# A change to a kernel

A Trainium2 kernel in raw Bass. Each change is traced through the code before it is run; then its result is given, and at the end why.

## The inputs

The reference program's inputs, by name, type and shape:

~~~text
x: float32 [8, 128, 512]
ctx_4096: float32 [8, 128, 512]
g_xattn: float32 [1]
g_ffn: float32 [1]
L0_xattn_Wq: float32 [1536, 512]
L0_xattn_Wk: float32 [384, 512]
L0_xattn_Wv: float32 [384, 512]
L0_xattn_Wo: float32 [512, 1536]
L0_ffn_gate_qweight: int32 [64, 1376]
L0_ffn_gate_scales: float32 [4, 1376]
L0_ffn_gate_qzeros: int32 [4, 172]
L0_ffn_gate_g_idx: int32 [512]
L0_ffn_up_qweight: int32 [64, 1376]
L0_ffn_up_scales: float32 [4, 1376]
L0_ffn_up_qzeros: int32 [4, 172]
L0_ffn_up_g_idx: int32 [512]
L0_ffn_down_qweight: int32 [172, 512]
L0_ffn_down_scales: float32 [10, 512]
L0_ffn_down_qzeros: int32 [10, 64]
L0_ffn_down_g_idx: int32 [1376]
~~~

## The kernel

This version passes the check below. Parts that the changes do not touch are left out, as marked.

~~~python
from contextlib import ExitStack
import concourse.bass as bass
from concourse import mybir
F32 = mybir.dt.float32
F32R = mybir.dt.float32r
I32 = mybir.dt.int32
ALU = mybir.AluOpType
ACT = mybir.ActivationFunctionType
AX = mybir.AxisListType
P = 128
BATCH, TOK, D = 8, 128, 512
HEADS, KV, HD = 16, 4, 96
GROUP = HEADS // KV
DC = D // P
PAIRS = BATCH // 2
QT = 3
TAIL = 32
INTER = 1376
NT = (INTER + P - 1) // P
LAST_N = INTER - (NT - 1) * P
SCALE = float(HD) ** -0.5
EPS = 1e-5
HIGH, LOW = 0, 1
PASSES = ((HIGH, HIGH), (HIGH, LOW), (LOW, HIGH))
PACK = 8
# ... lines 26 to 55 stand in the diff
        if last and 3 * i + k >= NT:
            continue
        rows = LAST_N if last and 3 * i + k == NT - 1 else P
# ... lines 59 to 64 stand in the diff
        def sem(name):
            return top.enter_context(nc.semaphore(name))
        def sbuf(stack, name, shape, dt=F32):
            return stack.enter_context(nc.sbuf_tensor(name, shape, dt))
# ... lines 69 to 74 stand in the diff
        ident = sbuf(top, "ident", [P, P])
        gates = sbuf(top, "gates", [P, 2])
        tgate = sbuf(top, "tgate", [P, 2])
# ... lines 78 to 82 left out
        att = ExitStack()
        wqT = sbuf(att, "wqT", [P, 2, DC, HEADS * HD], F32R)
        wkT = sbuf(att, "wkT", [P, 2, DC, KV * HD], F32R)
# ... lines 86 to 92 stand in the diff
        sums = sbuf(att, "sums", [P, 2, GROUP])
        rsums = sbuf(att, "rsums", [P, 2, GROUP])
# ... lines 95 to 108 stand in the diff
            wv_raw = sbuf(raw, "wv_raw", [P, QT, D])
            wo_raw = sbuf(raw, "wo_raw", [P, DC, KV * QT, P])
        qT = [sbuf(att, f"qT{n}", [P, 2, QT, 2 * TOK], F32R) for n in range(2)]
        q3T = [sbuf(att, f"q3T{n}", [P, 2, 2 * TOK], F32R) for n in range(2)]
        kT = sbuf(att, "kT", [P, 2, QT, 512], F32R)
        k3T = sbuf(att, "k3T", [P, 2, 512], F32R)
        v_sb = sbuf(att, "v_sb", [P, 2, 4, KV * HD], F32R)
        probs = sbuf(att, "probs", [P, 2, GROUP, 256])
        pT = sbuf(att, "pT", [P, 2, 2, 512], F32R)
# ... lines 118 to 134 left out
        x_in = sem("x_in")
        ln_stat = sem("ln_stat")
        ln_var = sem("ln_var")
        ln_rstd = sem("ln_rstd")
# ... lines 139 to 153 stand in the diff
        x1_in = [sem("x1_in0"), sem("x1_in1")]
        f_stat, f_mv, f_var, f_rstd, f_ln = (sem(n) for n in ("f_stat", "f_mv", "f_var", "f_rstd", "f_ln"))
        xt_full, xt_high, xt_low = sem("xt_full"), sem("xt_high"), sem("xt_low")
# ... lines 157 to 165 left out
        def _(sp):
# ... lines 167 to 171 left out
            for kv in range(KV):
                rows, dst = Wq[kv * GROUP * HD:(kv + 1) * GROUP * HD], wq_raw[:, kv * QT:(kv + 1) * QT]
                sp.dma_start(dst[0:HD], rows[0:QT * HD].rearrange("(j p) d -> p j d", p=HD)).then_inc(wq_in, 16)
                sp.dma_start(dst[HD:P], rows[QT * HD:].rearrange("(j p) d -> p j d", p=TAIL)).then_inc(wq_in, 16)
            for b in range(DC):
                cols = Wo[b * P:(b + 1) * P].rearrange("p (k c) -> p k c", k=KV)
                dst = wo_raw[:, b].rearrange("p (k j) e -> p k j e", k=KV)
                for kv in range(KV):
# ... lines 180 to 233 stand in the diff
                body(i, False)
            body(PAIRS - 1, True)
            sp.wait_ge(x1_out, PAIRS * 32)
            sp.wait_ge(w_out, 16 * (BLOCKS_PER_PAIR * PAIRS - 1))
# ... lines 238 to 270 left out
        def _(pool):
# ... lines 272 to 278 left out
            def ln_power(n):
                pool.wait_ge(ln_var, n)
                nc.gpsimd.tensor_tensor(out=rstd[:, 0:2], in0=veps[:, 0:2], in1=neg_half[:, 0:2], op=ALU.pow).then_inc(ln_rstd, 1)
            def carry():
                pool.sem_inc(passed_p, 1)
            def normalise(i, u):
                pool.wait_ge(recip, i * UNITS + (u + 1))
                carry()
                for h in range(GROUP):
                    op = nc.gpsimd.tensor_scalar(probs[:, u % 2, h], probs[:, u % 2, h], rsums[:, u % 2, h:h + 1], 1.0,
                                                 ALU.mult, ALU.mult)
# ... lines 290 to 325 stand in the diff
            for m in range(BATCH):
                pool.wait_ge(f_var, m + 1)
                nc.gpsimd.tensor_tensor(out=rstd[:, m % 2:m % 2 + 1], in0=veps[:, m % 2:m % 2 + 1],
                                        in1=neg_half[:, 0:1], op=ALU.pow).then_inc(f_rstd, 1)
        @block.scalar
        def _(act):
# ... lines 332 to 334 left out
            act.dma_start(gidx_i[:, 0:DC], gate[3].rearrange("(c p) -> p c", p=P), allow_slow_non_contiguous=True).then_inc(small_in, 16)
            act.dma_start(gidx_i[:, DC:2 * DC], up[3].rearrange("(c p) -> p c", p=P), allow_slow_non_contiguous=True).then_inc(small_in, 16)
            act.dma_start(gidx_i[:, 2 * DC:2 * DC + NT - 1],
                           down[3][0:(NT - 1) * P].rearrange("(c p) -> p c", p=P), allow_slow_non_contiguous=True).then_inc(small_in, 16)
# ... lines 339 to 368 stand in the diff
                    act.wait_ge(maxed, i * UNITS + (u + 1))
                    for h in range(GROUP):
# ... lines 371 to 398 stand in the diff
                for m in range(2):
                    nc.scalar.activation(wgu[:, HIGH, m, :, n * P:n * P + w], st_gu[:, n % 2, m, :, 0:w], ACT.Copy)
                nc.scalar.activation(wd[0:w, HIGH, n], st_d[0:w, n % 2], ACT.Copy).then_inc(w_high, 1)
            split_w(0)
            for m in range(BATCH):
                act.wait_ge(xt_full, m + 1)
                bank = ps_pt[:, m % 4] if m % 4 < 2 else ps_ring[:, m % 4 - 2]
# ... lines 406 to 408 left out
            for hf in range(2):
                for n in range(NT):
                    w, at = (P if n < NT - 1 else LAST_N), hf * NT + n
# ... lines 412 to 417 left out
                    act.wait_ge(h_done, at + 1)
                    if at >= 2:
                        act.wait_ge(down_done, at - 1)
                    nc.scalar.activation(hidden[0:w, at % 2, HIGH], silu[0:w, at % 2], ACT.Copy).then_inc(h_high, 1)
# ... lines 422 to 427 stand in the diff
                    nc.vector.bn_stats(bn[:, m], xin[:, m]).then_inc(ln_stat, 1)
                base = i_next * 5
# ... lines 430 to 435 left out
            def layer_norm_apply(i_next):
# ... lines 437 to 439 left out
                op.then_inc(ln_done, 1)
                nc.vector.memset(bn[:, 3], 0.0).then_inc(ln_stat, 1)
            def low(high_done, bank, dst, hi, cols=512, shape=None, scale=None):
                dve.wait_ge(ring_high, high_done)
# ... lines 444 to 454 stand in the diff
            layer_norm(0, 32)
            for job in range(2 * QT + HEADS * HD // P):
                dst, t = (wkT, job) if job < QT else (wvT, job - QT) if job < 2 * QT else (wqT, job - 2 * QT)
# ... lines 458 to 460 left out
            first = 2 * QT + HEADS * HD // P
            for t in range(KV * QT):
# ... lines 463 to 471 stand in the diff
            for cols, groups in ((slice(0, 2 * DC), GATE_GROUPS), (slice(2 * DC, 2 * DC + NT), DOWN_GROUPS)):
                nc.vector.tensor_scalar(gneg[:, cols], gidx[:, cols], 0.0, float(groups), ALU.is_lt, ALU.mult).then_inc(gi_chain, 1)
            dve.wait_ge(gi_chain, 4)
            nc.vector.tensor_tensor(gidx[:], gidx[:], gneg[:], ALU.add).then_inc(gi_chain, 1)
            dve.wait_ge(gi_chain, 5)
            for cols, groups in ((slice(0, 2 * DC), GATE_GROUPS), (slice(2 * DC, 2 * DC + NT), DOWN_GROUPS)):
                nc.vector.tensor_scalar(gidx[:, cols], gidx[:, cols], 0.0, float(groups - 1), ALU.max, ALU.min).then_inc(gi_chain, 1)
# ... lines 479 to 522 stand in the diff
                    dve.wait_ge(s_full, i * UNITS + (u + 1))
                    nc.vector.tensor_reduce(negmax[:, u % 2], ps_scores[:, u % 2].rearrange("p (h s) -> p h s", h=GROUP),
                                            AX.X, ALU.max, negate=True).then_inc(maxed, 1)
                def reciprocals(u):
                    dve.wait_ge(expd, i * UNITS + (u + 1))
                    nc.vector.reciprocal(rsums[:, u % 2], sums[:, u % 2]).then_inc(recip, 1)
                def attention_out(u):
# ... lines 530 to 579 stand in the diff
                for m in range(2):
                    nc.vector.tensor_tensor(wgu[:, LOW, m, :, n * P:n * P + w], st_gu[:, n % 2, m, :, 0:w],
# ... lines 582 to 584 left out
            def x2_low(m):
                dve.wait_ge(xt_high, m + 1)
                bank = ps_pt[:, m % 4] if m % 4 < 2 else ps_ring[:, m % 4 - 2]
                cols = slice(m * P, (m + 1) * P)
# ... lines 589 to 626 left out
        def _(pe):
            pe.wait_ge(const_ready, 2)
            def transpose_job(job, tiles):
                if job >= 2:
                    pe.wait_ge(ring_free, job - 1)
                for c, t in enumerate(tiles):
                    op = nc.tensor.transpose(ps_ring[:, job % 2, c * P:(c + 1) * P], t, ident[:])
                op.then_inc(ring_full, 1)
# ... lines 635 to 640 left out
            pe.wait_ge(wq_in, 32 * KV)
            for t in range(KV * QT):
                transpose_job(2 * QT + t, [wq_raw[:, t, c * P:(c + 1) * P] for c in range(DC)])
# ... lines 644 to 655 stand in the diff
                def product(dst, stationary, moving):
                    for c in range(DC):
# ... lines 658 to 661 left out
                def project(job):
                    bank = open_slot(job)
                    if job[0] == "K":
                        cols = slice(int(job[1]) * P, (int(job[1]) + 1) * P)
                        op = product(bank, lambda a, c: wkT[:, a, c, cols], lambda b, c: hT[:, b, c])
                    elif job[0] == "V":
                        m = int(job[1])
                        op = product(bank[:, 0:KV * HD], lambda a, c: hT[:, a, c, m], lambda b, c: wvT[:, b, c])
                    elif job[0] == "Q":
                        t = int(job[1]) * QT + int(job[3])
                        op = product(bank[:, 0:2 * TOK], lambda a, c: wqT[:, a, c, t * P:(t + 1) * P],
                                     lambda b, c: hT[:, b, c, 0:2])
                    else:
                        m = int(job[1])
                        if m == 0:
                            pe.wait_ge(ln_done, i + 2)
                            pe.wait_ge(x_in, i * 32 + 64)
                        for c in range(DC):
# ... lines 680 to 699 stand in the diff
                            op = nc.tensor.matmul(ps_scores[:, b, h * 256:(h + 1) * 256], stat, mov, start=(n == 0),
                                                  stop=(n == len(PASSES) - 1), skip_group_check=True)
                    op.then_inc(s_full, 1)
                def transpose_probs(u):
                    pe.wait_ge(normed, i * UNITS + (u + 1))
                    for t in range(2):
                        for h in range(GROUP):
                            op = nc.tensor.transpose(ps_pt[:, t, h * P:(h + 1) * P], probs[:, u % 2, h, t * P:(t + 1) * P], ident[:])
                        op.then_inc(pt_full, 1)
                def attend(u):
                    kv, b = u // 2, u % 2
                    bank = open_slot(f"O{u}")
                    if u == 0:
                        pe.wait_ge(ring_free, ring.done("V3"))
                    for t in range(2):
                        pe.wait_ge(pt_low, i * (2 * UNITS) + (2 * u + t + 1))
                        block_ = b if t == 0 else 2 + b
                        for n, (pa, pb) in enumerate(PASSES):
# ... lines 718 to 754 stand in the diff
                    pe.wait_ge(xt_low, m - 3)
                bank = ps_pt[:, m % 4] if m % 4 < 2 else ps_ring[:, m % 4 - 2]
# ... lines 757 to 759 left out
            def down_tile(hf, n):
                w, at = (P if n < NT - 1 else LAST_N), hf * NT + n
# ... lines 762 to 813 left out
~~~

## The check

Each version is built for the chip and then run in the instruction-level simulator with its race detector on. The run must end, and the outputs must be finite and agree with the reference within bounds. A version can fail by a data race, a semaphore race, a deadlock, NaN or inf, wrong values, a read of memory that it has not written, or a refusal by the build. The simulator fills memory that was never written with NaN and refuses most reads of bytes that still belong to an earlier tile.

## Change 1, to the kernel above

~~~diff
--- before.py
+++ after.py
@@ -26,30 +26,53 @@
 ZB = 2
 NB = INTER // ZB
 GATE_GROUPS, DOWN_GROUPS = D // P, INTER // P
-SPREAD = {0: ("Q2.0", "Q2.1"), 1: ("Q2.2",), 2: ("Q3.0", "Q3.1"), 3: ("Q3.2",), 4: ("H0", "H1"), 5: ("H2", "H3")}
 UNITS = 2 * KV
-def ring_jobs(last):
-    jobs = ["K0", "K1", "K2", "Q0.0", "Q0.1", "Q0.2", "V0", "V1", "V2", "V3", "Q1.0", "Q1.1", "Q1.2"]
-    for u in range(UNITS):
-        jobs += [j for j in SPREAD.get(u, ()) if not (last and j[0] == "H")] + [f"O{u}"]
-    return jobs
-PRO_SPLIT = 2 * QT + HEADS * HD // P + DC
-PRO_JOBS = PRO_SPLIT + HEADS * HD // P
-PAIR_JOBS = len(ring_jobs(False))
-PAIR_SPLIT = PAIR_JOBS - UNITS
+NEXT_HEAD = "H0 H1 H2 H3"
+NEXT_Q0 = "Q0.0 Q0.1 Q0.2"
+NEXT_K = "K0 K1 K2"
+PRO_STEPS = f"{NEXT_HEAD} {NEXT_Q0} {NEXT_K} S8 Q1.0 Q1.1 R8 Q1.2".split()
+def pair_steps(last):
+    head, q0, k, q1a, q1b = ("",) * 5 if last else (NEXT_HEAD, NEXT_Q0, NEXT_K, "S8 Q1.0 Q1.1 R8", "Q1.2")
+    ln, apply = ("", "") if last else ("L", "A")
+    return f"""
+        S1 V0 V1 R1 V2 V3
+        P0 S2 Q2.0 D0 R2 Q2.1 O0
+        P1 S3 Q2.2 D1 R3 Y0 {ln} O1
+        P2 S4 Q3.0 D2 R4 Y1 O2
+        P3 S5 Q3.1 Q3.2 D3 R5 Y2 {apply} O3
+        P4 S6 {head} D4 R6 Y3 O4
+        P5 S7 {q0} D5 R7 Y4 O5
+        P6 {k} D6 Y5 O6
+        P7 {q1a} Y6 O7 {q1b} Y7""".split()
+def ring_jobs(steps):
+    return [s for s in steps if s[0] in "VQHKOY"]
+W_SPLIT = 2 * QT + HEADS * HD // P
+W_JOBS = W_SPLIT + HEADS * HD // P
+PRO_JOBS = W_JOBS + len(ring_jobs(PRO_STEPS))
+PRO_SPLIT = W_SPLIT + len(ring_jobs(PRO_STEPS))
+PAIR_JOBS = len(ring_jobs(pair_steps(False)))
+PAIR_SPLIT = PAIR_JOBS - 2 * UNITS
+ATT_JOBS = PRO_JOBS + (PAIRS - 1) * PAIR_JOBS + len(ring_jobs(pair_steps(True)))
 class Ring:
-    def __init__(self, i, last):
-        self.jobs = ring_jobs(last)
-        self.split = [j for j in self.jobs if j[0] != "O"]
-        self.i = i
+    def __init__(self, i, steps):
+        self.jobs = ring_jobs(steps)
+        self.split = [j for j in self.jobs if j[0] not in "OY"]
+        self.steps = steps
+        if isinstance(i, int) and i < 0:
+            self.first, self.first_split = W_JOBS, W_SPLIT
+            self.before = self.first - 1
+        else:
+            self.first, self.first_split = i * PAIR_JOBS + PRO_JOBS, i * PAIR_SPLIT + PRO_SPLIT
+            self.before = self.first
     def bank(self, job):
         return self.jobs.index(job) % 2
     def done(self, job):
-        return self.i * PAIR_JOBS + (PRO_JOBS + self.jobs.index(job) + 1)
+        return self.first + (self.jobs.index(job) + 1)
     def slot(self, job):
-        return self.i * PAIR_JOBS + (PRO_JOBS + max(self.jobs.index(job) - 1, 0))
+        n = self.jobs.index(job)
+        return self.first + (n - 1) if n else self.before
     def high(self, job):
-        return self.i * PAIR_SPLIT + (PRO_SPLIT + self.split.index(job) + 1)
+        return self.first_split + (self.split.index(job) + 1)
 def dequant_blocks(i, last):
     out = [("gate", 0, i, P), ("gate", 1, i, P), ("up", 0, i, P), ("up", 1, i, P)]
     for k in range(3):
@@ -59,6 +82,8 @@
         out.append(("down", 0, i * 3 + k, rows))
     return out
 BLOCKS_PER_PAIR = 7
+ZROWS = GATE_GROUPS * ZB
+ZTAB = 2 * ZROWS + DOWN_GROUPS
 def build(nc, x, ctx, g_xattn, g_ffn, Wq, Wk, Wv, Wo, gate, up, down, out):
     quant = {"gate": gate, "up": up, "down": down}
     with ExitStack() as top:
@@ -69,6 +94,8 @@
         x1_scratch = nc.dram_tensor("x1_scratch", (BATCH, TOK, D), F32, kind="Internal").ap()
         wgu_scratch = nc.dram_tensor("wgu_scratch", (2, DC, P, INTER), F32, kind="Internal").ap()
         wd_scratch = nc.dram_tensor("wd_scratch", (NT * P, D), F32, kind="Internal").ap()
+        table_gu = nc.dram_tensor("table_gu", (2, GATE_GROUPS * ZB, 2, NB), F32, kind="Internal").ap()
+        table_d = nc.dram_tensor("table_d", (DOWN_GROUPS, 2, D), F32, kind="Internal").ap()
         ps_scores = top.enter_context(nc.psum_tensor("ps_scores", [P, 2, GROUP * 256], F32))
         ps_pt = top.enter_context(nc.psum_tensor("ps_pt", [P, 2, 512], F32))
         ps_ring = top.enter_context(nc.psum_tensor("ps_ring", [P, 2, 512], F32))
@@ -86,7 +113,7 @@
         wvT = sbuf(att, "wvT", [P, 2, DC, KV * HD], F32R)
         hT = sbuf(att, "hT", [P, 2, DC, 4, P], F32R)
         woT = sbuf(att, "woT", [P, KV * QT, D])
-        oT = sbuf(att, "oT", [P, KV * QT, 2 * TOK])
+        oT = sbuf(att, "oT", [P, 2, QT, TOK])
         xin = sbuf(att, "xin", [P, 4, D])
         xres = sbuf(att, "xres", [P, 2, D])
         negmax = sbuf(att, "negmax", [P, 2, GROUP])
@@ -95,14 +122,12 @@
         gidx_i = sbuf(att, "gidx_i", [P, 2 * DC + NT], I32)
         gidx = sbuf(att, "gidx", [P, 2 * DC + NT])
         gneg = sbuf(att, "gneg", [P, 2 * DC + NT])
-        idx = sbuf(att, "idx", [P, 1], I32)
+        idx = sbuf(att, "idx", [P, 2], I32)
         shift_row = sbuf(att, "shift_row", [P, 1], I32)
         shift_col = sbuf(att, "shift_col", [P, PACK], I32)
         rowno = sbuf(att, "rowno", [P, 1], I32)
-        dq_q = sbuf(att, "dq_q", [P, NB], I32)
-        dq_z = sbuf(att, "dq_z", [P, NB], I32)
-        dq_zraw = sbuf(att, "dq_zraw", [P, NB // PACK], I32)
-        dq_s = sbuf(att, "dq_s", [P, NB])
+        dq_q = sbuf(att, "dq_q", [P, 2, NB], I32)
+        dq_t = sbuf(att, "dq_t", [P, 2, 2 * NB])
         with ExitStack() as raw:
             wq_raw = sbuf(raw, "wq_raw", [P, KV * QT, D])
             wk_raw = sbuf(raw, "wk_raw", [P, QT, D])
@@ -139,15 +164,14 @@
         ln_done = sem("ln_done")
         tanh_done = sem("tanh_done")
         ring_full, ring_high, ring_free = sem("ring_full"), sem("ring_high"), sem("ring_free")
-        k3_in = sem("k3_in")
-        q3_in = [sem("q3_in0"), sem("q3_in1")]
         s_full, maxed, expd, recip, normed = (sem(n) for n in ("s_full", "maxed", "expd", "recip", "normed"))
         pt_full, pt_high, pt_low = sem("pt_full"), sem("pt_high"), sem("pt_low")
-        y_full, y_free = sem("y_full"), sem("y_free")
         xres_in, x1_out = sem("xres_in"), sem("x1_out")
         gi_chain = sem("gi_chain")
-        idx_ready, gathered, q_in, unpacked, w_ready, w_out, dq_chain = (
-            sem(n) for n in ("idx_ready", "gathered", "q_in", "unpacked", "w_ready", "w_out", "dq_chain"))
+        zraw_clear, zraw_in, table_out, z_chain = (sem(n) for n in ("zraw_clear", "zraw_in", "table_out", "z_chain"))
+        gathered, q_in = [sem("gathered0"), sem("gathered1")], [sem("q_in0"), sem("q_in1")]
+        idx_ready, unpacked, w_ready, w_out, dq_chain = (
+            sem(n) for n in ("idx_ready", "unpacked", "w_ready", "w_out", "dq_chain"))
         stage_in = [sem("stage_in0"), sem("stage_in1")]
         w_high, w_low = sem("w_high"), sem("w_low")
         passed_v, passed_p = sem("passed_v"), sem("passed_p")
@@ -180,54 +204,53 @@
                     sp.dma_start(dst[:, kv, :, 0:HD], cols[:, kv, 0:QT * HD].rearrange("p (j e) -> p j e", j=QT)).then_inc(wo_in, 16)
                     sp.dma_start(dst[:, kv, :, HD:P], cols[:, kv, QT * HD:].rearrange("p (j e) -> p j e", j=QT)).then_inc(wo_in, 16)
             sp.dma_start(xres[:], in_rows(x, 0)).then_inc(xres_in, 16)
+            sp.wait_ge(zraw_clear, 1)
+            for m, name in enumerate(("gate", "up")):
+                sp.dma_start(dq_q[m * ZROWS:(m + 1) * ZROWS, 0, 0:NB // PACK],
+                             quant[name][2].rearrange("g (b n) -> (g b) n", b=ZB)).then_inc(zraw_in, 16)
+                sp.dma_start(table_gu[m, :, 0, :], quant[name][1].rearrange("g (b n) -> (g b) n", b=ZB)).then_inc(table_out, 16)
+            sp.dma_start(dq_q[2 * ZROWS:2 * ZROWS + DOWN_GROUPS, 0, 0:D // PACK], down[2]).then_inc(zraw_in, 16)
+            sp.dma_start(table_d[:, 0, :], down[1]).then_inc(table_out, 16)
+            sp.wait_ge(z_chain, 2)
+            zeros = dq_t[:, 1]
+            for m in range(2):
+                sp.dma_start(table_gu[m, :, 1, :], zeros[m * ZROWS:(m + 1) * ZROWS, 0:NB]).then_inc(table_out, 16)
+            sp.dma_start(table_d[:, 1, :], zeros[2 * ZROWS:2 * ZROWS + DOWN_GROUPS, 0:D]).then_inc(table_out, 16)
             def raw_block(i, last, k):
                 name, cb, t, rows = dequant_blocks(i, last)[k]
                 qw = quant[name][0]
                 width, cols = (NB, INTER) if name != "down" else (D, D)
-                first = i * BLOCKS_PER_PAIR + k
-                if k > 0 or last:
-                    sp.wait_ge(w_out, first * 16)
+                if k >= 2:
+                    sp.wait_ge(w_out, i * (BLOCKS_PER_PAIR * 16) + (k - 1) * 16)
                 src = bass.AP(qw.tensor, t * (P // PACK * cols) + cb * NB, [[cols, rows // PACK], [0, PACK], [1, width]])
-                sp.dma_start(dq_q[0:rows, 0:width], src).then_inc(q_in, 16)
+                sp.dma_start(dq_q[0:rows, k % 2, 0:width], src).then_inc(q_in[k % 2], 16)
             def store_block(i, last, k):
                 name, cb, t, rows = dequant_blocks(i, last)[k]
                 sp.wait_ge(w_ready, i * BLOCKS_PER_PAIR + (k + 1))
                 if name == "down":
                     dst = wd_scratch[bass.ds(t * P, rows)]
-                    sp.dma_start(dst, dq_q[0:rows, 0:D].bitcast(F32)).then_inc(w_out, 16)
+                    sp.dma_start(dst, dq_q[0:rows, k % 2, 0:D].bitcast(F32)).then_inc(w_out, 16)
                 else:
                     dst = wgu_scratch[("gate", "up").index(name)].rearrange("c p n -> (c p) n")
-                    sp.dma_start(dst[bass.ds(t * P, P), cb * NB:(cb + 1) * NB], dq_q[:].bitcast(F32)).then_inc(w_out, 16)
+                    sp.dma_start(dst[bass.ds(t * P, P), cb * NB:(cb + 1) * NB], dq_q[:, k % 2].bitcast(F32)).then_inc(w_out, 16)
             def body(i, last):
-                ring = Ring(i, last)
+                ring = Ring(i, pair_steps(last))
                 blocks = len(dequant_blocks(i, last))
                 if not last:
-                    sp.wait_ge(ring_full, i * PAIR_JOBS + PRO_JOBS)
+                    sp.wait_ge(ring_full, ring.first)
                     sp.dma_start(xin[:, 0:2, :], in_rows(x, i + 1)).then_inc(x_in, 16)
                     sp.dma_start(xin[:, 2:4, :], in_rows(ctx, i + 1)).then_inc(x_in, 16)
-                def tails(dst, src, done, width):
-                    for j in range(QT):
-                        sp.dma_start(dst[TAIL * j:TAIL * (j + 1), :, 0:width].bitcast(F32), src[HD:P, :, j, 0:width].bitcast(F32)).then_inc(done, 16)
-                sp.wait_ge(ring_free, ring.done("K2"))
-                tails(k3T, kT, k3_in, 512)
-                sp.wait_ge(ring_free, ring.done("Q0.2"))
-                tails(q3T[0], qT[0], q3_in[0], 2 * TOK)
-                sp.wait_ge(ring_free, ring.done("Q1.2"))
-                tails(q3T[1], qT[1], q3_in[1], 2 * TOK)
                 raw_block(i, last, 0)
-                for u in range(UNITS):
-                    if u in (1, 3):
-                        kv = (u + 3) // 2
-                        sp.wait_ge(ring_free, ring.done(f"Q{kv}.2"))
-                        tails(q3T[kv % 2], qT[kv % 2], q3_in[kv % 2], 2 * TOK)
-                    if 1 <= u <= blocks:
-                        store_block(i, last, u - 1)
-                        if u < blocks:
-                            raw_block(i, last, u)
+                raw_block(i, last, 1)
+                for k in range(blocks):
+                    store_block(i, last, k)
+                    if k + 2 < blocks:
+                        raw_block(i, last, k + 2)
                 for b in range(2):
-                    sp.wait_ge(y_free, i * 2 + (b + 1))
+                    sp.wait_ge(ring_free, ring.done(f"Y{UNITS - 2 + b}"))
                     sp.dma_start(x1_scratch[bass.ds(i * 2 + b, 1)].rearrange("b p d -> (b p) d"), xres[:, b]).then_inc(x1_out, 16)
                 if not last:
+                    sp.wait_ge(w_out, i * (BLOCKS_PER_PAIR * 16) + BLOCKS_PER_PAIR * 16)
                     sp.wait_ge(x1_out, i * 32 + 32)
                     sp.dma_start(xres[:], in_rows(x, i + 1)).then_inc(xres_in, 16)
             with sp.Fori(0, PAIRS - 1, 1) as i:
@@ -290,36 +313,41 @@
                 op.then_inc(normed, 1)
             def gather(i, last, k):
                 name, cb, t, rows = dequant_blocks(i, last)[k]
-                _, scales, zeros, _ = quant[name]
-                width, split = (NB, ZB) if name != "down" else (D, 1)
+                width = NB if name != "down" else D
+                table = table_d if name == "down" else table_gu.rearrange("m g t n -> (m g) t n")
                 pool.wait_ge(idx_ready, i * BLOCKS_PER_PAIR + (k + 1))
-                if k > 0 or last:
-                    pool.wait_ge(w_ready, i * BLOCKS_PER_PAIR + k)
+                if k >= 2:
+                    pool.wait_ge(w_ready, i * BLOCKS_PER_PAIR + (k - 1))
                 carry()
-                at = bass.IndirectOffsetOnAxis(ap=idx[0:rows, 0:1], axis=0)
-                nc.gpsimd.indirect_dma_start(dq_s[0:rows, 0:width], None, scales.rearrange("g (b n) -> (g b) n", b=split), at).then_inc(gathered, 16)
-                nc.gpsimd.indirect_dma_start(dq_zraw[0:rows, 0:width // PACK], None, zeros.rearrange("g (b n) -> (g b) n", b=split), at).then_inc(gathered, 16)
+                at = bass.IndirectOffsetOnAxis(ap=idx[0:rows, k % 2:k % 2 + 1], axis=0)
+                nc.gpsimd.indirect_dma_start(dq_t[0:rows, k % 2, 0:2 * width], None, table.rearrange("g t n -> g (t n)"), at).then_inc(gathered[k % 2], 16)
             def rescale(i, last, k):
                 name, cb, t, rows = dequant_blocks(i, last)[k]
                 width = NB if name != "down" else D
                 pool.wait_ge(unpacked, i * BLOCKS_PER_PAIR + (k + 1))
-                w = dq_q[0:rows, 0:width].bitcast(F32)
-                nc.gpsimd.tensor_tensor(out=w, in0=w, in1=dq_s[0:rows, 0:width], op=ALU.mult).then_inc(w_ready, 1)
+                w = dq_q[0:rows, k % 2, 0:width].bitcast(F32)
+                nc.gpsimd.tensor_tensor(out=w, in0=w, in1=dq_t[0:rows, k % 2, 0:width], op=ALU.mult).then_inc(w_ready, 1)
             pool.wait_ge(const_ready, 3)
             ln_power(1)
+            pool.wait_ge(table_out, 16 * 6)
+            def follow(i, last, steps):
+                blocks = len(dequant_blocks(i, last))
+                for step in steps:
+                    n = int(step[1]) if step[1:] else 0
+                    if step[0] == "R":
+                        normalise(i, n)
+                    elif step[0] == "D" and n < blocks:
+                        if n + 1 < blocks:
+                            gather(i, last, n + 1)
+                        rescale(i, last, n)
+                    elif step == "L":
+                        ln_power(i + 2)
             def body(i, last):
-                blocks = len(dequant_blocks(i, last))
-                normalise(i, 0)
-                normalise(i, 1)
-                for u in range(UNITS):
-                    if u < blocks:
-                        gather(i, last, u)
-                    if u == 1 and not last:
-                        ln_power(i + 2)
-                    if u + 2 < UNITS:
-                        normalise(i, u + 2)
-                    if u < blocks:
-                        rescale(i, last, u)
+                gather(i, last, 0)
+                follow(i, last, pair_steps(last))
+                if not last:
+                    pool.wait_ge(w_ready, i * BLOCKS_PER_PAIR + BLOCKS_PER_PAIR)
+            follow(-1, False, PRO_STEPS)
             with pool.Fori(0, PAIRS - 1, 1) as i:
                 body(i, False)
             body(PAIRS - 1, True)
@@ -339,30 +367,33 @@
             act.dma_start(gidx_i[0:LAST_N, 2 * DC + NT - 1:], down[3][(NT - 1) * P:].rearrange("(c p) -> p c", c=1), allow_slow_non_contiguous=True).then_inc(small_in, 16)
             act.wait_ge(small_in, 96)
             nc.scalar.activation(tgate[:], gates[:], ACT.Tanh).then_inc(tanh_done, 1)
-            def high(job_done, bank, dst, cols=512, rows=P, shape=None, scale=1.0):
+            def high(job_done, bank, dst, cols=512, shape=None, scale=1.0):
                 act.wait_ge(ring_full, job_done)
-                src = ps_ring[0:rows, bank, 0:cols]
+                src = ps_ring[:, bank, 0:cols]
                 if shape:
                     src = src.rearrange(*shape[0], **shape[1])
+                if isinstance(dst, list):
+                    nc.scalar.activation(dst[1], src[HD:P], ACT.Copy, scale=scale)
+                    dst, src = dst[0], src[0:HD]
                 nc.scalar.activation(dst, src, ACT.Copy, scale=scale).then_inc(ring_high, 1)
             by_chunk = (("p (c n) -> p c n",), {"c": DC})
             for job in range(2 * QT + HEADS * HD // P):
                 dst, t = (wkT, job) if job < QT else (wvT, job - QT) if job < 2 * QT else (wqT, job - 2 * QT)
                 high(job + 1, job % 2, dst[:, HIGH, :, t * P:(t + 1) * P], shape=by_chunk)
-            for m in range(DC):
-                job = PRO_JOBS - DC + m
-                high(job + 1, job % 2, hT[:, HIGH, :, m, :], shape=by_chunk)
-            def body(i, last):
-                ring = Ring(i, last)
+            def follow(i, steps):
+                ring = Ring(i, steps)
                 def evacuate(job):
                     done, bank = ring.done(job), ring.bank(job)
                     if job[0] == "K":
-                        dst = kT[:, HIGH, int(job[1])].rearrange("p (b t s) -> p t b s", b=2, t=2)
-                        high(done, bank, dst, shape=(("p (t b s) -> p t b s",), {"b": 2, "t": 2}))
+                        j = int(job[1])
+                        high(done, bank, [kT[0:HD, HIGH, j].rearrange("p (b t s) -> p t b s", b=2, t=2),
+                                          k3T[TAIL * j:TAIL * (j + 1), HIGH].rearrange("p (b t s) -> p t b s", b=2, t=2)],
+                             shape=(("p (t b s) -> p t b s",), {"b": 2, "t": 2}))
                     elif job[0] == "V":
                         high(done, bank, v_sb[:, HIGH, int(job[1])], KV * HD)
                     elif job[0] == "Q":
-                        high(done, bank, qT[int(job[1]) % 2][:, HIGH, int(job[3])], 2 * TOK, scale=SCALE)
+                        g, j = int(job[1]) % 2, int(job[3])
+                        high(done, bank, [qT[g][0:HD, HIGH, j], q3T[g][TAIL * j:TAIL * (j + 1), HIGH]], 2 * TOK, scale=SCALE)
                     else:
                         high(done, bank, hT[:, HIGH, :, int(job[1]), :], shape=by_chunk)
                 def exponentials(u):
@@ -371,28 +402,22 @@
                         op = nc.scalar.activation(probs[:, u % 2, h], ps_scores[:, u % 2, h * 256:(h + 1) * 256], ACT.Exp,
                                                   bias=negmax[:, u % 2, h:h + 1], accum_out=sums[:, u % 2, h:h + 1])
                     op.then_inc(expd, 1)
-                for job in ("K0", "K1", "K2", "Q0.0", "Q0.1", "Q0.2"):
-                    evacuate(job)
-                exponentials(0)
-                evacuate("V0")
-                evacuate("V1")
-                exponentials(1)
-                for job in ("V2", "V3", "Q1.0", "Q1.1", "Q1.2"):
-                    evacuate(job)
-                for u in range(UNITS):
-                    for t in range(2):
-                        act.wait_ge(pt_full, i * (2 * UNITS) + (2 * u + t + 1))
-                        nc.scalar.activation(pT[:, HIGH, t], ps_pt[:, t], ACT.Copy).then_inc(pt_high, 1)
-                    if u + 2 < UNITS:
-                        exponentials(u + 2)
-                    for job in SPREAD.get(u, ()):
-                        if not (last and job[0] == "H"):
-                            evacuate(job)
+                for step in steps:
+                    if step in ring.split:
+                        evacuate(step)
+                    elif step[0] == "S":
+                        exponentials(int(step[1]))
+                    elif step[0] == "P":
+                        for t in range(2):
+                            act.wait_ge(pt_full, i * (2 * UNITS) + (2 * int(step[1]) + t + 1))
+                            nc.scalar.activation(pT[:, HIGH, t], ps_pt[:, t], ACT.Copy).then_inc(pt_high, 1)
+            def body(i, last):
+                follow(i, pair_steps(last))
+            follow(-1, PRO_STEPS)
             with act.Fori(0, PAIRS - 1, 1) as i:
                 body(i, False)
             body(PAIRS - 1, True)
-            act.wait_ge(y_full, 2 * PAIRS)
-            act.wait_ge(y_free, 2 * PAIRS)
+            act.wait_ge(ring_free, ATT_JOBS)
             def split_w(n):
                 w = P if n < NT - 1 else LAST_N
                 act.wait_ge(stage_in[n % 2], 48 * (n // 2 + 1))
@@ -422,6 +447,7 @@
         @block.vector
         def _(dve):
             nc.vector.memset(gidx_i[:], 0).then_inc(gi_chain, 1)
+            nc.vector.memset(dq_q[:, 0, 0:NB // PACK], 0).then_inc(zraw_clear, 1)
             def layer_norm(i_next, wait_in):
                 dve.wait_ge(x_in, wait_in)
                 for m in range(2):
@@ -444,11 +470,15 @@
                 src = ps_ring[:, bank, 0:cols]
                 if shape:
                     src = src.rearrange(*shape[0], **shape[1])
-                if scale is None:
-                    nc.vector.tensor_tensor(dst, src, hi.bitcast(F32), ALU.subtract).then_inc(ring_free, 1)
-                else:
-                    nc.vector.scalar_tensor_tensor(out=dst, in0=src, scalar=scale, in1=hi.bitcast(F32), op0=ALU.mult,
-                                                   op1=ALU.subtract).then_inc(ring_free, 1)
+                def rest(dst, src, hi):
+                    if scale is None:
+                        return nc.vector.tensor_tensor(dst, src, hi.bitcast(F32), ALU.subtract)
+                    return nc.vector.scalar_tensor_tensor(out=dst, in0=src, scalar=scale, in1=hi.bitcast(F32), op0=ALU.mult,
+                                                          op1=ALU.subtract)
+                if isinstance(dst, list):
+                    rest(dst[1], src[HD:P], hi[1])
+                    dst, hi, src = dst[0], hi[0], src[0:HD]
+                rest(dst, src, hi).then_inc(ring_free, 1)
             dve.wait_ge(const_ready, 5)
             nc.vector.tensor_scalar(shift_row[:], rowno[:], PACK - 1, 2, ALU.bitwise_and, ALU.logical_shift_left).then_inc(shifts_ready, 1)
             by_chunk = (("p (c n) -> p c n",), {"c": DC})
@@ -463,9 +493,6 @@
                 job = first + t
                 dve.wait_ge(ring_full, job + 1)
                 nc.vector.tensor_copy(woT[:, t], ps_ring[:, job % 2]).then_inc(ring_free, 1)
-            for m in range(DC):
-                job = PRO_JOBS - DC + m
-                low(first + m + 1, job % 2, hT[:, LOW, :, m, :], hT[:, HIGH, :, m, :], shape=by_chunk)
             dve.wait_ge(small_in, 96)
             nc.vector.tensor_copy(gidx[:], gidx_i[:]).then_inc(gi_chain, 1)
             dve.wait_ge(gi_chain, 2)
@@ -479,44 +506,52 @@
             dve.wait_ge(gi_chain, 7)
             dve.wait_ge(shifts_ready, 1)
             dve.wait_ge(tanh_done, 1)
+            dve.wait_ge(zraw_in, 48)
+            zeros = dq_t[0:ZTAB, 1, 0:NB].bitcast(I32)
+            nc.vector.tensor_tensor(zeros.rearrange("p (c j) -> p c j", j=PACK),
+                                    dq_q[0:ZTAB, 0, 0:NB // PACK].unsqueeze(2).to_broadcast([ZTAB, NB // PACK, PACK]),
+                                    shift_col[0:ZTAB].unsqueeze(1).to_broadcast([ZTAB, NB // PACK, PACK]),
+                                    ALU.logical_shift_right).then_inc(z_chain, 1)
+            dve.wait_ge(z_chain, 1)
+            nc.vector.tensor_scalar(zeros, zeros, PACK * 2 - 1, None, ALU.bitwise_and).then_inc(z_chain, 1)
             def indices(i, last, k):
                 name, cb, t, rows = dequant_blocks(i, last)[k]
                 col = {"gate": 0, "up": DC, "down": 2 * DC}[name] + t
                 split = ZB if name != "down" else 1
-                nc.vector.tensor_scalar(idx[:], gidx[:, bass.ds(col, 1)], float(split), float(cb), ALU.mult, ALU.add).then_inc(idx_ready, 1)
+                cb += ZROWS if name == "up" else 0
+                nc.vector.tensor_scalar(idx[:, k % 2:k % 2 + 1], gidx[:, bass.ds(col, 1)], float(split), float(cb), ALU.mult, ALU.add).then_inc(idx_ready, 1)
             def unpack(i, last, k):
                 name, cb, t, rows = dequant_blocks(i, last)[k]
                 width = NB if name != "down" else D
                 n = i * BLOCKS_PER_PAIR + (k + 1)
-                dve.wait_ge(gathered, n * 32)
-                z = dq_z[0:rows, 0:width]
-                nc.vector.tensor_tensor(z.rearrange("p (c j) -> p c j", j=PACK),
-                                        dq_zraw[0:rows, 0:width // PACK].unsqueeze(2).to_broadcast([rows, width // PACK, PACK]),
-                                        shift_col[0:rows].unsqueeze(1).to_broadcast([rows, width // PACK, PACK]),
-                                        ALU.logical_shift_right).then_inc(dq_chain, 1)
-                dve.wait_ge(q_in, n * 16)
-                q = dq_q[0:rows, 0:width]
+                transfers = i * (16 * ((BLOCKS_PER_PAIR + 1 - k % 2) // 2)) + 16 * (k // 2 + 1)
+                dve.wait_ge(q_in[k % 2], transfers)
+                q = dq_q[0:rows, k % 2, 0:width]
                 nc.vector.tensor_scalar(q, q, shift_row[0:rows, 0:1], PACK * 2 - 1, ALU.logical_shift_right,
                                         ALU.bitwise_and).then_inc(dq_chain, 1)
-                dve.wait_ge(dq_chain, i * (3 * BLOCKS_PER_PAIR) + (3 * k + 1))
-                nc.vector.tensor_scalar(z, z, PACK * 2 - 1, None, ALU.bitwise_and).then_inc(dq_chain, 1)
-                dve.wait_ge(dq_chain, i * (3 * BLOCKS_PER_PAIR) + (3 * k + 3))
-                nc.vector.scalar_tensor_tensor(out=q.bitcast(F32), in0=q, scalar=1.0, in1=z, op0=ALU.subtract,
+                dve.wait_ge(gathered[k % 2], transfers)
+                dve.wait_ge(dq_chain, n)
+                nc.vector.scalar_tensor_tensor(out=q.bitcast(F32), in0=q, scalar=1.0,
+                                               in1=dq_t[0:rows, k % 2, width:2 * width].bitcast(I32), op0=ALU.subtract,
                                                op1=ALU.subtract).then_inc(unpacked, 1)
-            def body(i, last):
-                ring = Ring(i, last)
+            def follow(i, last, steps):
+                ring = Ring(i, steps)
                 blocks = len(dequant_blocks(i, last))
                 def evacuate(job):
                     done, bank = ring.high(job), ring.bank(job)
                     if job[0] == "K":
+                        j = int(job[1])
                         def dst(part):
-                            return kT[:, part, int(job[1])].rearrange("p (b t s) -> p t b s", b=2, t=2)
+                            return [kT[0:HD, part, j].rearrange("p (b t s) -> p t b s", b=2, t=2),
+                                    k3T[TAIL * j:TAIL * (j + 1), part].rearrange("p (b t s) -> p t b s", b=2, t=2)]
                         low(done, bank, dst(LOW), dst(HIGH), shape=(("p (t b s) -> p t b s",), {"b": 2, "t": 2}))
                     elif job[0] == "V":
                         low(done, bank, v_sb[:, LOW, int(job[1])], v_sb[:, HIGH, int(job[1])], KV * HD)
                     elif job[0] == "Q":
-                        q = qT[int(job[1]) % 2]
-                        low(done, bank, q[:, LOW, int(job[3])], q[:, HIGH, int(job[3])], 2 * TOK, scale=SCALE)
+                        q, j = int(job[1]) % 2, int(job[3])
+                        def dst(part):
+                            return [qT[q][0:HD, part, j], q3T[q][TAIL * j:TAIL * (j + 1), part]]
+                        low(done, bank, dst(LOW), dst(HIGH), 2 * TOK, scale=SCALE)
                     else:
                         low(done, bank, hT[:, LOW, :, int(job[1]), :], hT[:, HIGH, :, int(job[1]), :], shape=by_chunk)
                 def maxima(u):
@@ -530,50 +565,52 @@
                     kv, b = u // 2, u % 2
                     dve.wait_ge(ring_full, ring.done(f"O{u}"))
                     o = ps_ring[0:HD, ring.bank(f"O{u}")].rearrange("p (h q) -> p h q", h=GROUP)
-                    tiles = oT[:, kv * QT:(kv + 1) * QT, b * TOK:(b + 1) * TOK]
+                    tiles = oT[:, b]
                     for j in range(QT):
                         nc.vector.tensor_copy(tiles[HD:P, j], o[TAIL * j:TAIL * (j + 1), GROUP - 1])
                     nc.vector.tensor_copy(tiles[0:HD], o[:, 0:QT]).then_inc(ring_free, 1)
-                for job in ("K0", "K1", "K2", "Q0.0", "Q0.1", "Q0.2"):
-                    evacuate(job)
-                maxima(0)
-                maxima(1)
-                evacuate("V0")
-                reciprocals(0)
-                evacuate("V1")
-                reciprocals(1)
-                for job in ("V2", "V3", "Q1.0", "Q1.1", "Q1.2"):
-                    evacuate(job)
-                for u in range(UNITS):
-                    for t in range(2):
-                        dve.wait_ge(pt_high, i * (2 * UNITS) + (2 * u + t + 1))
-                        nc.vector.tensor_tensor(pT[:, LOW, t], ps_pt[:, t], pT[:, HIGH, t].bitcast(F32), ALU.subtract).then_inc(pt_low, 1)
-                    if u + 2 < UNITS:
-                        maxima(u + 2)
-                    if u < blocks:
-                        indices(i, last, u)
-                    for job in SPREAD.get(u, ()):
-                        if not (last and job[0] == "H"):
-                            evacuate(job)
-                    if u == 1 and not last:
+                def add_projection(u):
+                    b = u % 2
+                    if u < 2:
+                        dve.wait_ge(xres_in, i * 16 + 16)
+                    else:
+                        dve.wait_ge(ring_free, ring.done(f"Y{u - 2}"))
+                    dve.wait_ge(ring_full, ring.done(f"Y{u}"))
+                    nc.vector.scalar_tensor_tensor(out=xres[:, b], in0=ps_ring[:, ring.bank(f"Y{u}")], scalar=tgate[:, 0:1],
+                                                   in1=xres[:, b], op0=ALU.mult, op1=ALU.add).then_inc(ring_free, 1)
+                for step in steps:
+                    n = int(step[1]) if step[1:] else 0
+                    if step in ring.split:
+                        evacuate(step)
+                    elif step[0] == "S":
+                        maxima(n)
+                    elif step[0] == "R":
+                        reciprocals(n)
+                    elif step[0] == "P":
+                        for t in range(2):
+                            dve.wait_ge(pt_high, i * (2 * UNITS) + (2 * n + t + 1))
+                            nc.vector.tensor_tensor(pT[:, LOW, t], ps_pt[:, t], pT[:, HIGH, t].bitcast(F32), ALU.subtract).then_inc(pt_low, 1)
+                    elif step[0] == "O":
+                        attention_out(n)
+                    elif step[0] == "Y":
+                        add_projection(n)
+                    elif step[0] == "D" and n < blocks:
+                        unpack(i, last, n)
+                        if n + 2 < blocks:
+                            indices(i, last, n + 2)
+                    elif step == "L":
                         layer_norm(i + 1, i * 32 + 64)
-                    if u + 2 < UNITS:
-                        reciprocals(u + 2)
-                    if u == 2 and not last:
+                    elif step == "A":
                         layer_norm_apply(i + 1)
-                    if u < blocks:
-                        unpack(i, last, u)
-                    attention_out(u)
-                dve.wait_ge(xres_in, i * 16 + 16)
-                for b in range(2):
-                    dve.wait_ge(y_full, i * 2 + (b + 1))
-                    nc.vector.scalar_tensor_tensor(out=xres[:, b], in0=ps_scores[:, b, 0:D], scalar=tgate[:, 0:1],
-                                                   in1=xres[:, b], op0=ALU.mult, op1=ALU.add).then_inc(y_free, 1)
+            def body(i, last):
+                indices(i, last, 0)
+                indices(i, last, 1)
+                follow(i, last, pair_steps(last))
+            follow(-1, False, PRO_STEPS)
             with dve.Fori(0, PAIRS - 1, 1) as i:
                 body(i, False)
             body(PAIRS - 1, True)
-            dve.wait_ge(y_full, 2 * PAIRS)
-            dve.wait_ge(y_free, 2 * PAIRS)
+            dve.wait_ge(ring_free, ATT_JOBS)
             def split_w(n):
                 w = P if n < NT - 1 else LAST_N
                 dve.wait_ge(w_high, n + 1)
@@ -644,12 +681,8 @@
             pe.wait_ge(wo_in, 32 * KV * DC)
             for t in range(KV * QT):
                 transpose_job(2 * QT + KV * QT + t, [wo_raw[:, b, t] for b in range(DC)])
-            pe.wait_ge(ln_done, 1)
-            pe.wait_ge(x_in, 32)
-            for m in range(DC):
-                transpose_job(PRO_JOBS - DC + m, [xin[:, m, c * P:(c + 1) * P] for c in range(DC)])
-            def body(i, last):
-                ring = Ring(i, last)
+            def follow(i, steps):
+                ring = Ring(i, steps)
                 def open_slot(job):
                     pe.wait_ge(ring_free, ring.slot(job))
                     return ps_ring[:, ring.bank(job)]
@@ -680,20 +713,16 @@
                             op = nc.tensor.transpose(bank[:, c * P:(c + 1) * P], xin[:, m, c * P:(c + 1) * P], ident[:])
                     op.then_inc(ring_full, 1)
                 def scores(u):
-                    kv, b = u // 2, u % 2
-                    if u == 0:
-                        pe.wait_ge(ring_free, ring.done("Q0.2"))
-                    if b == 0:
+                    kv, b = u // 2 % KV, u % 2
+                    if u == UNITS:
+                        pe.wait_ge(ring_free, ring.done("K2"))
+                    elif u == 2:
+                        pe.wait_ge(ring_free, ring.first)
+                    elif b == 0:
                         pe.wait_ge(ring_free, ring.done(f"Q{kv}.2"))
-                    if u >= 2:
-                        pe.wait_ge(expd, i * UNITS + (u - 1))
-                    if kv == KV - 1 and b == 0:
-                        pe.wait_ge(k3_in, i * 48 + 48)
                     q = slice(b * TOK, (b + 1) * TOK)
                     s = slice(b * 256, (b + 1) * 256)
                     for h in range(GROUP):
-                        if h == GROUP - 1 and b == 0:
-                            pe.wait_ge(q3_in[kv % 2], i * 96 + (kv // 2 + 1) * 48)
                         for n, (pa, pb) in enumerate(PASSES):
                             stat = qT[kv % 2][0:HD, pa, h, q] if h < QT else q3T[kv % 2][0:HD, pa, q]
                             mov = kT[0:HD, pb, kv, s] if kv < QT else k3T[0:HD, pb, s]
@@ -718,37 +747,24 @@
                             op = nc.tensor.matmul(bank[0:HD], v_sb[:, pa, block_, kv * HD:(kv + 1) * HD], pT[:, pb, t],
                                                   start=(t == 0 and n == 0), stop=(t == 1 and n == len(PASSES) - 1))
                     op.then_inc(ring_full, 1)
-                def project_out(b, kvs):
-                    for kv in kvs:
-                        pe.wait_ge(ring_free, ring.done(f"O{2 * kv + b}"))
-                        for j in range(QT):
-                            t = kv * QT + j
-                            op = nc.tensor.matmul(ps_scores[:, b, 0:D], oT[:, t, b * TOK:(b + 1) * TOK], woT[:, t],
-                                                  start=(t == 0), stop=(t == KV * QT - 1), skip_group_check=True)
-                    if kv == KV - 1:
-                        op.then_inc(y_full, 1)
-                for job in ("K0", "K1", "K2", "Q0.0", "Q0.1", "Q0.2"):
-                    project(job)
-                scores(0)
-                scores(1)
-                for job in ("V0", "V1", "V2", "V3", "Q1.0", "Q1.1", "Q1.2"):
-                    project(job)
-                for u in range(UNITS):
-                    transpose_probs(u)
-                    if u + 2 < UNITS:
-                        scores(u + 2)
-                    for job in SPREAD.get(u, ()):
-                        if not (last and job[0] == "H"):
-                            project(job)
-                    if u >= UNITS - 2:
-                        project_out(u % 2, range(KV - 1))
-                    attend(u)
-                project_out(0, [KV - 1])
-                project_out(1, [KV - 1])
+                def project_out(u):
+                    bank = open_slot(f"Y{u}")
+                    pe.wait_ge(ring_free, ring.done(f"O{u}"))
+                    for j in range(QT):
+                        op = nc.tensor.matmul(bank, oT[:, u % 2, j], woT[:, u // 2 * QT + j], start=(j == 0), stop=(j == QT - 1))
+                    op.then_inc(ring_full, 1)
+                for step in steps:
+                    if step in ring.split:
+                        project(step)
+                    elif step[0] in "SPOY":
+                        {"S": scores, "P": transpose_probs, "O": attend, "Y": project_out}[step[0]](int(step[1]))
+            def body(i, last):
+                follow(i, pair_steps(last))
+            follow(-1, PRO_STEPS)
             with pe.Fori(0, PAIRS - 1, 1) as i:
                 body(i, False)
             body(PAIRS - 1, True)
-            pe.wait_ge(y_free, 2 * PAIRS)
+            pe.wait_ge(ring_free, ATT_JOBS)
             for m in range(BATCH):
                 pe.wait_ge(f_ln, m + 1)
                 if m >= 4:
~~~

### Trace

1. Hunks in diff order.
 - `ring_jobs` now comes from a shared step list. `PRO_STEPS`, `pair_steps`, `W_SPLIT`, `W_JOBS` and `ATT_JOBS` are new, and `Ring` counts from `first`/`before`.
 - `ZROWS`, `ZTAB`, DRAM `table_gu` and `table_d` are new. `oT` shrinks, `idx` becomes [P,2], `dq_q` gets two slots, and `dq_t` replaces `dq_z`, `dq_zraw` and `dq_s`.
 - Semaphores `k3_in`, `q3_in`, `y_full` and `y_free` go. `zraw_clear`, `zraw_in`, `table_out` and `z_chain` come. `gathered` and `q_in` become pairs.
 - sp: builds the tables, double-buffers raw blocks, and drops the tail DMAs.
 - pool: one gather per block, then `follow`.
 - scalar and vector: K and Q evacuate in two pieces, rows 0:96 and rows 96:128 into `k3T`/`q3T`.
 - vector: zero table, new `unpack`, `add_projection`.
 - tensor: `scores` loses the `expd` wait; `project_out(u)` uses ring banks.

2. Ring counts. `W_SPLIT` = 6+12 = 18 and `W_JOBS` = 30. The prologue has 4 H + 3 Q0 + 3 K + 3 Q1 = 13 jobs, so `PRO_JOBS` = 43 and `PRO_SPLIT` = 31. A pair has 4 V, 6 Q2/Q3, 4 H, 3 Q0, 3 K, 3 Q1, 8 O and 8 Y = 39, of which 23 are split. The last pair has 26. `ATT_JOBS` = 43+117+26 = 186, and `Ring(3)` gives first 160, end 186. These agree.

3. Is bank parity broken by odd 43 and 39? Q1.2 is prologue index 12, bank 0, and V0 is index 0, also bank 0. V0 waits `self.before` = `first` = 43, so everything is freed. V1 waits `first`+0. Later jobs wait `first + (n-1)`, which is job n-2 freed. In the prologue H0 waits 29: job 28, bank 0, is freed. Closed for every trip.

4. hT before use. Prologue Q0.0 is n=4 and waits 30+3, so H0 to H2 are freed; it reads `hT[:, b, c, 0:2]`, only H0 and H1. K0 is n=7, with H3 freed. H jobs in a pair come after Q3.2, the last reader of the old hT, and evacuation waits `ring_full`, behind those matmuls in program order.

5. Removed `expd` wait. Scores(2) writes `ps_scores[:, 0]`, read by exponentials(0). P0 precedes S2 and waits `normed` ≥ i*8+1; that follows `recip`, which follows `expd`. S8 follows P6, and S1 of the next pair follows P7, which waited `normed` i*8+8. The same chain covers negmax, sums, rsums and probs, since S(u) always follows P(u-2).

6. Unit numbering: prologue S8 with i=-1 gives -8+9 = 1; pair S1 gives i*8+2; pair S8 gives i*8+9 = (i+1)*8+1. Continuous.

7. Removed `k3_in` and `q3_in`. The tails are now written before the increment: `nc.scalar.activation(dst[1], ...)` and then the main piece with `ring_high`. ScalarE and VectorE queues are strict FIFO according to the Trainium skill's PSUM page, and DVE's last piece raises `ring_free`. S8 waits K2 freed, S2 waits `ring.first` (Q1.2 included), S4 waits Q2.2, S6 waits Q3.2. Overwrites: Q2 into `qT[0]` follows S2 (last reader S1), Q3 follows S4 (last reader S3), next Q0 follows S7 (last reader S5), next Q1 follows P7 (last reader S7), next K follows S7. All are carried by `ring_full`.

8. Operand legality of the tail: in0 is PSUM partitions 96:128, in1 is SBUF partitions 32j. The Trainium skill's Vector engine page restricts start partitions between two SBUF inputs; here only one input is in SBUF, and only one in PSUM. Output and in1 share 32j. Shapes are [32,256], or [32,2,2,128] for K. Nothing is refused by a stated rule.

9. Do `kT`/`qT`, which reuse the raw weights' space, get written too early? Q0.0's `ring_full` is 35; all 30 raw transposes precede it on TensorE. Closed.

10. Output path. O(u) writes `oT[:, u%2]`, whose last reader is Y(u-2). The order O0, Y0 O1, Y1 O2, …, Y6 O7 Y7 puts Y(u-2) before O(u) on TensorE, so `ring_full` of O(u) suffices. Y(u) waits O(u) freed. The xres add waits Y(u-2), and for u<2 waits `xres_in` i*16+16. The x1 stores wait Y6 and Y7. The reload waits `x1_out` i*32+32.

11. Zero table. The memset covers 86 columns of slot 0; `zraw_clear` precedes the DMAs into rows 0:8, 8:16 and 16:26. `zraw_in` reaches 48 from three DMAs. The shift reads 26 rows ([26,86,8]) and writes `dq_t` slot 1, 688 columns. `z_chain` 2 gates the copies out. `table_out` totals 2+1+2+1 = 6 DMAs, and pool waits 96 before any gather, so slot 1 is not overwritten early and every table byte is written. sp's `raw_block(0)` follows `z_chain` 2, after the read of `dq_q`. The table wait follows `ln_power(1)`, so the first layer norm is not blocked.

12. Gather indices: gate g*2+cb in 0..7, up plus 8, of 16 rows of 1376; down 0..9, rows of 1024. Zeros lie at `width:2*width`. In range.

13. Dequant counts. k even gives 64 per pair (blocks 0,2,4,6), k odd 48. Block 2 of pair 1: 64+32 = 96, the sixth even transfer. `raw_block(2)` waits `w_out` i*112+16, with only store 0 newly issued; `raw_block(3)` waits +32. Unwaited blocks 0 and 1 follow the pair-end wait of +112. Gather(n+1) waits `w_ready` n, so rescale(n-1), the slot's last reader, is done. Pool's pair-end `w_ready` wait covers gather 0 and 1. `indices(n+2)` follows unpack(n), which waited gather(n), so idx is free. `dq_chain` rises once per block and n = i*7+k+1. The last pair has 6 blocks.

14. Cyclic wait? Engines follow one step order. sp's next-pair x load waits only `ring.first`. D0 needs gather(0), issued at pool's body start after `indices(0)`. D1 needs gather(1), issued before rescale(0). D2's raw block needs store 0, from rescale(0). L precedes A, and A precedes H. xres for pair i+1 comes after Y7 of pair i. No cycle.

15. Space: `oT` -9216, `dq_q` +2752, `dq_z` -2752, `dq_zraw` -344, `dq_s` -2752, `dq_t` +11008, idx +4: net -1300 bytes. The total does not grow.

16. P and pT: P(u) follows O(u-1), which waited `pt_low`, so ps_pt and pT are free. `carry()` totals are unchanged (32 normalise, 27 gather); any waits on `passed_p` are not printed.

17. Nothing found fails. The riskiest access is scores(2) over `ps_scores[:, 0]` without `expd`, closed by `pe.wait_ge(normed, ...)` in P0. Next is the odd ring parity, closed by `self.before = self.first`. The remaining doubt is the tail operands' differing start partitions across PSUM and SBUF, and unprinted lines. The forecast is a pass.

Verdict before the run: it passes the check (chance of passing: 82 in 100).

### Result

The version passed the check.

## Why change 1 passed

A near version failed with a semaphore race:

~~~text
SemaphoreRace: DVE (I-1481) waits for semaphore $133 q_in >= 16, which can be met by SP (I-133) (incremented it to 16) and also by SP (I-138) (incremented it to 32): on hardware the wait may pass after either.
~~~

From that version to this one:

~~~diff
--- before.py
+++ after.py
@@ -170,6 +170,7 @@
         gi_chain = sem("gi_chain")
         zraw_clear, zraw_in, table_out, z_chain = (sem(n) for n in ("zraw_clear", "zraw_in", "table_out", "z_chain"))
-        idx_ready, gathered, q_in, unpacked, w_ready, w_out, dq_chain = (
-            sem(n) for n in ("idx_ready", "gathered", "q_in", "unpacked", "w_ready", "w_out", "dq_chain"))
+        gathered, q_in = [sem("gathered0"), sem("gathered1")], [sem("q_in0"), sem("q_in1")]
+        idx_ready, unpacked, w_ready, w_out, dq_chain = (
+            sem(n) for n in ("idx_ready", "unpacked", "w_ready", "w_out", "dq_chain"))
         stage_in = [sem("stage_in0"), sem("stage_in1")]
         w_high, w_low = sem("w_high"), sem("w_low")
@@ -223,5 +224,5 @@
                     sp.wait_ge(w_out, i * (BLOCKS_PER_PAIR * 16) + (k - 1) * 16)
                 src = bass.AP(qw.tensor, t * (P // PACK * cols) + cb * NB, [[cols, rows // PACK], [0, PACK], [1, width]])
-                sp.dma_start(dq_q[0:rows, k % 2, 0:width], src).then_inc(q_in, 16)
+                sp.dma_start(dq_q[0:rows, k % 2, 0:width], src).then_inc(q_in[k % 2], 16)
             def store_block(i, last, k):
                 name, cb, t, rows = dequant_blocks(i, last)[k]
@@ -320,5 +321,5 @@
                 carry()
                 at = bass.IndirectOffsetOnAxis(ap=idx[0:rows, k % 2:k % 2 + 1], axis=0)
-                nc.gpsimd.indirect_dma_start(dq_t[0:rows, k % 2, 0:2 * width], None, table.rearrange("g t n -> g (t n)"), at).then_inc(gathered, 16)
+                nc.gpsimd.indirect_dma_start(dq_t[0:rows, k % 2, 0:2 * width], None, table.rearrange("g t n -> g (t n)"), at).then_inc(gathered[k % 2], 16)
             def rescale(i, last, k):
                 name, cb, t, rows = dequant_blocks(i, last)[k]
@@ -524,9 +525,10 @@
                 width = NB if name != "down" else D
                 n = i * BLOCKS_PER_PAIR + (k + 1)
-                dve.wait_ge(q_in, n * 16)
+                transfers = i * (16 * ((BLOCKS_PER_PAIR + 1 - k % 2) // 2)) + 16 * (k // 2 + 1)
+                dve.wait_ge(q_in[k % 2], transfers)
                 q = dq_q[0:rows, k % 2, 0:width]
                 nc.vector.tensor_scalar(q, q, shift_row[0:rows, 0:1], PACK * 2 - 1, ALU.logical_shift_right,
                                         ALU.bitwise_and).then_inc(dq_chain, 1)
-                dve.wait_ge(gathered, n * 16)
+                dve.wait_ge(gathered[k % 2], transfers)
                 dve.wait_ge(dq_chain, n)
                 nc.vector.scalar_tensor_tensor(out=q.bitcast(F32), in0=q, scalar=1.0,
~~~

The place most easily broken is the double buffering of the dequant blocks. `raw_block(i, last, 0)` and `raw_block(i, last, 1)` are issued with no wait between them, so two loads are in flight together. `q_in[k % 2]` gives each slot its own semaphore.

The near version counted both on one `q_in`. Its message has DVE's wait for 16 met by I-133 (to 16) or I-138 (to 32), likely blocks 0 and 1. `unpack` could then read slot 0 while its load is incomplete. The rule comes from the message and from the Trainium skill's DMA page: two DMAs in flight on one semaphore can fill each other's count, so where a wait is for one of them alone, use one semaphore per in-flight slot.

Within a slot the next load is ordered behind the wait. `raw_block` for block 2 needs `w_out` 16, hence store 0, `w_ready` 1, `unpacked` 1 and DVE's wait for `q_in[0]` at 16. The gathers are ordered alike: gather 2 needs `w_ready` 1, while gathers 0 and 1 can overlap. Across pairs sp waits for `w_out` +112 and pool for `w_ready` +7. `transfers` matches: 64 per pair for even blocks, 48 for odd, so pair 1 starts at 80 and 64.

The trace in hindsight. The forecast was right. Step 13 decided it: it recounted 64 and 48 per pair and the `w_out` and `w_ready` waits that keep one slot's transfers apart. It never said why `q_in` and `gathered` must be pairs, although two loads are in flight at once, so the risk that broke the near version was closed only by its counts. Steps 16 and 17 leave waits on `passed_p` to unprinted lines. The pass settles the doubt in step 17 about tail operands with different start partitions in PSUM and SBUF for the build and simulator only; a chip was not run.

To carry over. When a DMA-fed buffer goes from one slot to two, check whether two loads can be in flight on one completion semaphore. If so, give each slot its own, recount its per-iteration total for odd block counts, and find the wait that orders a slot's next load after the reader's wait.
